# A change to a kernel

A Trainium2 kernel in raw Bass. Each change is traced through the code before it is run; then its result is given, and at the end why.

## The inputs

From the reference program:

~~~python
kernel_name = 'mk_gnn_resnorm_d4_gnn_r64_1f97db'
~~~

The reference program's inputs, by name, type and shape:

~~~text
x: float32 [100000, 96]
src: int32 [50000]
dst: int32 [50000]
edge_weight1: float32 [50000, 1]
L1_gnn_W: float32 [96, 96]
L1_gnn_b: float32 [96]
L1_gnn_prelu_a: float32 [1]
L2_gnn_w2: float32 [2, 96, 96]
L2_gnn_b2: float32 [96]
L2_gnn_w3: float32 [3, 96, 96]
L2_gnn_b3: float32 [96]
L2_gnn_w4: float32 [4, 96, 96]
L2_gnn_b4: float32 [96]
L2_gnn_attn_w: float32 [288, 3]
L2_gnn_attn_b: float32 [3]
L2_gnn_fus_w: float32 [288, 96]
L2_gnn_fus_b: float32 [96]
L2_gnn_bn_gamma: float32 [96]
L2_gnn_bn_beta: float32 [96]
L3_gnn_W_l0: float32 [1, 96]
L3_gnn_b_l0: float32 [96]
L3_gnn_W_l1: float32 [96, 96]
L3_gnn_b_l1: float32 [96]
L3_gnn_W00: float32 [96, 96]
L3_gnn_b00: float32 [96]
L3_gnn_W01: float32 [96, 96]
L3_gnn_b01: float32 [96]
L3_gnn_W10: float32 [96, 96]
L3_gnn_b10: float32 [96]
L3_gnn_W11: float32 [96, 96]
L3_gnn_b11: float32 [96]
~~~

## The kernel

This version passes the check below. Parts that the changes do not touch are left out, as marked.

~~~python
from contextlib import ExitStack
import concourse.bass as bass
from concourse import mybir
P = 128
C = 96
WIDE = C + 4
MIX = 3 * C + 4
GROUP = 14
QUADS = ((0, 4), (4, 4), (8, 4), (12, 2))
# ... lines 10 to 15 stand in the diff
LN_EPS = 1e-5
BN_EPS = 1e-5
ALU = mybir.AluOpType
ACT = mybir.ActivationFunctionType
F32 = mybir.dt.float32
BF16 = mybir.dt.bfloat16
I32 = mybir.dt.int32
AX_X = mybir.AxisListType.X
class Order:
    def __init__(self, eng, sem):
        self.eng, self.sem, self.count, self.per = eng, sem, 0, None
    def step(self, ins):
        ins.then_inc(self.sem, 1)
        self.count = self.count + 1
    def wait(self):
        self.eng.wait_ge(self.sem, self.count)
def loop(eng, n, body, order=None):
# ... lines 33 to 44 left out
def spread(ap, n):
    return ap.unsqueeze(2).to_broadcast([P, ap.shape[1], n])
class Phase:
    def __init__(self, nc, name, sems):
        self.nc, self.name, self.names = nc, name, sems
    def __enter__(self):
        self.stack = ExitStack()
        self.sems = {s: self.nc.alloc_semaphore(f"{self.name}_{s}") for s in self.names}
        return self
    def sbuf(self, name, shape, dtype=F32):
        return self.stack.enter_context(self.nc.sbuf_tensor(f"{self.name}_{name}", shape, dtype))
    def psum(self, name, shape, dtype=F32):
        return self.stack.enter_context(self.nc.psum_tensor(f"{self.name}_{name}", shape, dtype))
    def block(self):
        return self.stack.enter_context(self.nc.Block())
# ... lines 60 to 64 left out
def constants(nc, k):
    with Phase(nc, "const", ["made", "loaded"]) as ph:
        made, loaded = ph.sems["made"], ph.sems["loaded"]
        block = ph.block()
        @block.gpsimd
        def _(pool):
# ... lines 71 to 78 left out
            def keep(ap, op, base, cm, step, n, fill):
                nc.gpsimd.affine_select(out=ap, in_=ap, compare_op=op, fill=fill, base=base,
                                        pattern=[[step, n]], channel_multiplier=cm).then_inc(made, 1)
# ... lines 82 to 85 left out
def sort_edges(nc, k, name, fields, table, fills=None, maps=None):
    L, E, W = k.L, k.E, len(fields)
    inner, outer = L.bit_length() - 1, (P * L).bit_length() - 1
    full, rem = E // L, E % L
    sems = ["filled", "loaded", "own", "shown", "turned", "copied", "sorted", "stored"]
    with Phase(nc, name, sems + (fills.SEMS if fills else []) + (maps.SEMS if maps else [])) as ph:
# ... lines 92 to 106 left out
        block = ph.block()
# ... lines 108 to 129 left out
            def _(pool):
                if fills:
                    fills.pool(ph, pool)
                if maps:
                    maps.pool(ph, pool)
# ... lines 135 to 205 left out
        def _(pe):
            for n in range(turns):
                rows = across if n % 2 else along
                pe.wait_ge(s["shown"], n + 1)
                for w in range(W):
                    for c in range(L // P):
                        ins = nc.tensor.transpose(turned[w][:, c * P:(c + 1) * P], rows[:, w, c * P:(c + 1) * P],
                                                  k.ident[:, :])
                ins.then_inc(s["turned"], 1)
        @block.scalar
        def _(act):
            for n in range(turns):
                into = along if n % 2 else across
                act.wait_ge(s["turned"], n + 1)
                for w in range(1, W):
                    ins = nc.scalar.activation(into[:, w, :], turned[w][:, 0:L], ACT.Copy)
                ins.then_inc(s["copied"], 1)
class MapScatter:
    SEMS = ["map_made", "map_scattered"]
    def __init__(self, nc, k, side, nodes):
        self.nc, self.k, self.side = nc, k, side
        self.node_map = nodes.rearrange("n (m two) -> (n m) two", two=2)
    def buffers(self, ph):
        self.entry = ph.sbuf("entry", [P, self.k.T, 2])
    def pool(self, ph, pool):
        nc, k, side = self.nc, self.k, self.side
        made, scattered = ph.sems["map_made"], ph.sems["map_scattered"]
        nc.gpsimd.tensor_copy(self.entry[:, :, 0], k.edge_row[:, :]).then_inc(made, 1)
        nc.gpsimd.tensor_copy(self.entry[:, :, 1], side.degree[:, :]).then_inc(made, 1)
        pool.wait_ge(made, 2)
        pool.nop(nofuse=True)
        for t in range(k.T):
            pool.indirect_dma_start(
                out=self.node_map, out_offset=bass.IndirectOffsetOnAxis(ap=side.map_end[:, t:t + 1], axis=0),
                in_=self.entry[:, t, :], in_offset=None, bounds_check=k.N * (WIDE // 2) - 1, oob_is_err=False).then_inc(scattered, 16)
        pool.wait_ge(scattered, 16 * k.T)
class Side:
    def __init__(self, name, stack, nc, T):
        def sb(what, shape, dtype=F32):
            return stack.enter_context(nc.sbuf_tensor(f"{name}_{what}", shape, dtype))
        self.name = name
# ... lines 247 to 252 stand in the diff
        self.carries = sb("carries", [P, P])
        self.is_end = sb("is_end", [P, T])
        self.fix_row = sb("fix_row", [P, 1], I32)
        self.fix_node = sb("fix_node", [P, 1], I32)
        self.fix_degree = sb("fix_degree", [P, 1])
        self.met = sb("met", [P, T, 4])
def load_side(nc, k, side, table, map_slot, weight=None):
    T = k.T
    names = ["loaded", "own", "shown", "spread", "counted", "carried"]
    with Phase(nc, f"load_{side.name}", names) as ph:
        s = ph.sems
        other = ph.sbuf("other", [P, T])
        after = ph.sbuf("after", [P, 1])
# ... lines 266 to 274 left out
        carried = ph.psum("carried", [P, 1])
        rows = [table[w, 0:k.EP].rearrange("(p t) -> p t", p=P) for w in range(2 if weight is None else 3)]
        n_loaded = 16 * (len(rows) + 1)
        block = ph.block()
        @block.sync
        def _(sp):
            sp.dma_start(side.key[:, :], rows[0]).then_inc(s["loaded"], 16)
            sp.dma_start(other[:, :], rows[1]).then_inc(s["loaded"], 16)
            if weight is not None:
                sp.dma_start(weight[:, :], rows[2]).then_inc(s["loaded"], 16)
# ... lines 285 to 289 left out
        def _(dve):
# ... lines 291 to 293 left out
            own.step(nc.vector.memset(side.joins[:, 0:1], 0.0))
            dve.wait_ge(s["loaded"], n_loaded)
            dve.sem_inc(s["shown"], 1)
            own.step(nc.vector.tensor_copy(side.other[:, :], other[:, :]))
            own.step(nc.vector.tensor_tensor(side.joins[:, 1:T], side.key[:, 1:T], side.key[:, 0:T - 1], ALU.is_equal))
            own.step(nc.vector.tensor_tensor(ends[:, 0:T - 1], side.key[:, 0:T - 1], side.key[:, 1:T], ALU.not_equal))
# ... lines 300 to 305 stand in the diff
            own.step(nc.vector.tensor_scalar(side.carries[:, :], spread_key[:, :], side.key[:, T - 1:T], None, ALU.is_equal))
            own.wait()
            own.step(nc.vector.tensor_tensor(side.carries[:, :], side.carries[:, :], k.later[:, 0, :], ALU.mult))
            own.wait()
            dve.sem_inc(s["counted"], 1)
            own.step(nc.vector.tensor_scalar(closed[:, :], length[:, :], float(T), None, ALU.is_lt))
# ... lines 312 to 337 left out
            dve.wait_ge(s["carried"], 1)
# ... lines 339 to 345 left out
        def _(pe):
            pe.wait_ge(s["shown"], 1)
            nc.tensor.transpose(spread_key[:, :], side.key[:, 0:1].to_broadcast([P, P]), k.ident[:, :])\
              .then_inc(s["spread"], 1)
            pe.wait_ge(s["counted"], 1)
            nc.tensor.matmul(carried[:, :], side.carries[:, :], counts[:, T - 1:T], start=True, stop=True)\
              .then_inc(s["carried"], 1)
# ... lines 353 to 357 left out
        block = ph.block()
        @block.gpsimd
        def _(pool):
            maps.pool(ph, pool)
        @block.sync
        def _(sp):
            features.sync_setup(ph, sp)
            for b in range(2 * pairs):
                features.store(ph, sp, b, b % 2)
            features.sync_end(ph, sp)
        @block.vector
        def _(dve):
            features.vector_setup(ph, dve)
            for b in range(2 * pairs):
                features.vector(ph, dve, b)
        @block.scalar
        def _(act):
            features.scalar_setup(ph, act)
            for b in range(2 * pairs):
                features.scalar(ph, act, b)
        @block.tensor
        def _(pe):
            features.tensor_setup(ph, pe)
            for b in range(2 * pairs):
                features.tensor(ph, pe, b)
def edge_pass(nc, k, name, side, finish, table, index, weight=None, added=None, scale=None, fix_scale=None,
              meets=None, jobs=()):
    batches = k.T // EDGE
    sets = 1 if jobs else 2
    lag = 2 if jobs else 0
    sems = ["own", "joined", "weighed", "chained", "copied", "tail", "carried", "fixed", "fix_added", "met", "rooted",
            "inverted"]
    sems += [f"gathered{h}" for h in range(RAW)] + [f"features{w}" for w in range(WORK)] + finish.SEMS
    width = table.shape[1]
    with Phase(nc, name, sems + [n for job in jobs for n in job.SEMS]) as ph:
        s = ph.sems
        raw_rows = ph.sbuf("raw", [P, RAW, EDGE, width])
        raw = raw_rows[:, :, :, 0:C]
        rows = ph.sbuf("rows", [P, WORK, EDGE, C])
        sums = ph.sbuf("sums", [P, WORK, EDGE, C])
        tail = ph.sbuf("tail", [P, C])
        fix = ph.sbuf("fix", [P, C])
# ... lines 400 to 406 left out
        total = [ph.psum(f"total{n}", [P, 512])[:, 0:4 * C].rearrange("p (n c) -> p n c", c=C)
                 for n in range(sets * len(PARTS))]
# ... lines 409 to 413 left out
        ph.edge = dict(side=side, sums=sums, total=total, scale=scale, batches=batches, sets=sets,
                       tail=tail, fix=fix, carried=carried, fix_scale=fix_scale)
# ... lines 416 to 418 left out
        block = ph.block()
        def arrived(eng, b):
            eng.wait_ge(s[f"gathered{b % RAW}"], (b // RAW + 1) * (16 * EDGE))
# ... lines 422 to 524 left out
        def _(pe):
# ... lines 526 to 532 left out
            pe.wait_ge(s["copied"], batches * len(PARTS))
            pe.wait_ge(s["tail"], 1)
            nc.tensor.matmul(carried, side.carries[:, :], tail[:, :], start=True, stop=True)\
              .then_inc(s["carried"], 1)
            finish.tensor_end(ph, pe)
        @block.scalar
        def _(act):
            def take_root(b):
                act.wait_ge(s["met"], 2 * b + 2)
                nc.scalar.activation(root[:, b % WORK, :], degree[:, b % WORK, :], ACT.Sqrt).then_inc(s["rooted"], 1)
# ... lines 543 to 547 left out
            for b in range(batches):
# ... lines 549 to 553 left out
                else:
                    arrived(act, b)
                    if meets is not None:
                        if b + lag < batches:
                            take_root(b + lag)
                        act.wait_ge(s["inverted"], b + 1)
                if b >= WORK:
                    act.wait_ge(s["chained"], (b - WORK + 1) * STEPS)
                for q, (g0, n) in enumerate(PARTS):
                    if added is not None:
                        ins = nc.scalar.activation(rows[:, w, g0:g0 + n, :], raw[:, h, g0:g0 + n, :], ACT.Relu)
                    else:
                        for g in range(g0, g0 + n):
                            t = b * EDGE + g
                            ins = nc.scalar.activation(rows[:, w, g, :], raw[:, h, g, :], ACT.Copy,
                                                       scale=weight[:, t:t + 1])
                    ins.then_inc(s["weighed"], 1)
# ... lines 571 to 575 left out
            if jobs:
                finish.scalar(ph, act, batches - 1)
            act.wait_ge(s["chained"], batches * STEPS)
            nc.scalar.activation(tail[:, :], bridge, ACT.Copy).then_inc(s["tail"], 1)
            act.wait_ge(s["carried"], 1)
            if fix_scale is None:
                nc.scalar.activation(fix[:, :], carried, ACT.Copy).then_inc(s["fixed"], 1)
# ... lines 583 to 588 stand in the diff
    normed, scaled_by_act, eps_value = False, False, LN_EPS
    width, lag, tail = C, 1, 1
    also = None
    def __init__(self, nc, k, tag, dense, batches, inputs, out, scatter=None):
        self.nc, self.k, self.tag, self.dense = nc, k, tag, dense
        self.first, self.count = batches[0], batches[1] - batches[0]
        self.inputs, self.out, self.scatter = inputs, out, scatter
# ... lines 596 to 598 left out
        self.SEMS = [f"{tag}_{s}" for s in ("setup", "own", "filled", "ready", "spare") + tuple(self.signals)]
# ... lines 600 to 604 left out
    def sb(self, ph, name, shape):
        return ph.sbuf(f"{self.tag}_{name}", shape)
# ... lines 607 to 613 left out
        self.wide_rows = self.sb(ph, "rows", [P, self.DEPTH, self.GROUP, self.width])
        self.rows = self.wide_rows[:, :, :, 0:C]
# ... lines 616 to 618 left out
                self.sb(ph, n, [P, 2, self.GROUP]) for n in ("total", "spread", "root", "inverse"))
# ... lines 620 to 624 left out
        for name, table in self.inputs:
            sp.dma_start(self.tiles[name][:, m, :, :], self.view(table, i)).then_inc(self.sem(ph, f"loaded{m}"), 16)
    def landed(self, ph, eng, i):
        eng.wait_ge(self.sem(ph, f"loaded{i % self.DEPTH}"), (i // self.DEPTH + 1) * 16 * len(self.inputs))
    def made(self, ph, eng, i):
        eng.wait_ge(self.sem(ph, "ready"), i + 1)
    def what(self, i):
        return self.wide_rows[:, i % self.DEPTH, :, :]
    def store(self, ph, sp, i):
        if self.out is None:
            return
        rows, stored = self.what(i), self.sem(ph, f"stored{i % self.DEPTH}")
        self.made(ph, sp, i)
        start = (self.first + i) * self.GROUP * P
        if self.dense and start + self.GROUP * P > self.out.shape[0]:
            left = max(self.out.shape[0] - start, 0)
            full, rem = left // self.GROUP, left % self.GROUP
            if full:
                sp.dma_start(self.out[start:start + full * self.GROUP, :].rearrange("(p g) c -> p g c", g=self.GROUP),
                             rows[0:full]).then_inc(stored, 16)
            if rem:
                sp.dma_start(self.out[start + full * self.GROUP:, :].rearrange("(p g) c -> p g c", p=1),
                             rows[full:full + 1, 0:rem, :]).then_inc(stored, 16)
# ... lines 648 to 668 left out
    def sync(self, ph, sp, q):
        if q >= 0 and q % 2 == 0:
            i = q // 2
            if i + self.LEAD < self.count:
                self.load(ph, sp, i + self.LEAD)
            if 0 <= i - self.lag < self.count:
                self.store(ph, sp, i - self.lag)
# ... lines 676 to 684 left out
        side, table, bound = self.scatter
        m = i % self.DEPTH
        self.made(ph, pool, i)
        pool.nop(nofuse=True)
# ... lines 689 to 694 left out
    def pool_end(self, ph, pool):
        for i in range(max(0, self.count - self.DEPTH), self.count):
            pool.wait_ge(self.sem(ph, f"scattered{i % self.DEPTH}"), 16 * self.GROUP * (i // self.DEPTH + 1))
# ... lines 698 to 703 left out
        self.own = Order(dve, self.sem(ph, "own"))
# ... lines 705 to 734 left out
            dve.wait_ge(self.sem(ph, "rooted"), i + 1)
            if i >= 2:
                dve.wait_ge(self.sem(ph, "ready"), i - 1)
            nc.vector.reciprocal(self.inverse[:, i % 2, :], self.root[:, i % 2, :]).then_inc(self.sem(ph, "inverted"), 1)
            if not self.scaled_by_act:
                dve.wait_ge(self.sem(ph, "inverted"), i + 1)
                dve.wait_ge(self.sem(ph, "squared"), i + 1)
                nc.vector.tensor_tensor(rows, rows, spread(self.inverse[:, i % 2, :], C), ALU.mult)\
                  .then_inc(self.sem(ph, "ready"), 1)
# ... lines 744 to 749 left out
            act.wait_ge(self.sem(ph, "inverted"), h + 1)
# ... lines 751 to 754 left out
            ins.then_inc(self.sem(ph, "ready"), 1)
# ... lines 756 to 765 left out
                    act.wait_ge(self.sem(ph, "ready"), i - 1)
                nc.scalar.activation(self.root[:, i % 2, :], self.spread[:, i % 2, :], ACT.Sqrt,
                                     bias=self.eps[:, 0:1], scale=1.0 / C).then_inc(self.sem(ph, "rooted"), 1)
    def vector_setup(self, ph, dve): pass
    def vector(self, ph, dve, q): pass
    def vector_end(self, ph, dve): pass
    def scalar_setup(self, ph, act): pass
    def scalar(self, ph, act, q): pass
# ... lines 774 to 777 left out
    def __init__(self, nc, k, tag, dense, batches, x, out, sums=None, skip=None, scatter=None, banks=2, turned_by_act=False):
        self.sums, self.skip, self.banks, self.turned_by_act = sums, skip, banks, turned_by_act
        inputs = [("x", x)] + [(n, t) for n, t in (("sums", sums), ("skip", skip)) if t is not None]
        super().__init__(nc, k, tag, dense, batches, inputs, out, scatter)
# ... lines 782 to 784 left out
        self.given = self.x_rows if self.sums is None else self.tiles["sums"]
# ... lines 786 to 801 left out
        into, what = self.turned_rows[0:C, q % 2, :, :], self.turned[q % self.banks][:, :, :]
        if act:
            self.nc.scalar.activation(into, what, ACT.Copy).then_inc(self.sem(ph, "copied"), 1)
        else:
            self.nc.vector.tensor_copy(into, what).then_inc(self.sem(ph, "copied"), 1)
    def add(self, ph, dve, i):
        if self.sums is not None and 0 <= i < self.count:
            m = i % self.DEPTH
            self.landed(ph, dve, i)
            self.nc.vector.tensor_tensor(self.given[:, m, :, :], self.given[:, m, :, :], self.x_rows[:, m, :, :],
                                         ALU.add).then_inc(self.sem(ph, "summed"), 1)
# ... lines 813 to 821 left out
                pe.wait_ge(self.sem(ph, "copied"), a - self.banks + 1)
# ... lines 823 to 826 left out
    def multiply(self, ph, pe, q, left, weights):
        if q >= self.banks:
            pe.wait_ge(self.sem(ph, "taken"), q - self.banks + 1)
        for j in range(4):
            ins = self.nc.tensor.matmul(self.product[q % self.banks][:, j, :], left[:, q % 2, j, :], weights,
                                        start=True, stop=True)
        ins.then_inc(self.sem(ph, "product"), 1)
# ... lines 834 to 836 left out
    def __init__(self, nc, k, tag, dense, batches, x, sources, out, sums=None, skip=None, scatter=None, banks=2,
                 turned_by_act=False, also=None):
        self.normed, self.sources, self.also = skip is not None, sources, also
        super().__init__(nc, k, tag, dense, batches, x, out, sums, skip, scatter, banks, turned_by_act)
    def buffers(self, ph):
        self.linear_buffers(ph)
        self.w0, self.c0 = self.sb(ph, "w0", [C, C]), self.sb(ph, "c0", [C, 1])
        self.w1 = self.sb(ph, "w1", [C + 1, C])
        self.hidden_rows = self.sb(ph, "hidden_rows", [C + 1, 2, 4, P])
        self.hidden = [ph.psum(f"{self.tag}_hidden{n}", [C, 4, P]) for n in range(self.banks)]
# ... lines 847 to 901 left out
            pe.wait_ge(self.sem(ph, "copied"), h + 1)
# ... lines 903 to 911 left out
    normed, width, after_turn = True, WIDE, "product"
    def __init__(self, nc, k, tag, dense, batches, x, W, b, slope, out, sums=None, scatter=None, turned_by_act=False):
        self.W, self.b, self.slope = W, b, slope
        super().__init__(nc, k, tag, dense, batches, x, out, sums, None, scatter, 2, turned_by_act)
# ... lines 916 to 920 left out
            self.scaled = self.sb(ph, "scaled", [P, self.GROUP, C])
# ... lines 922 to 978 left out
    def scalar(self, ph, act, q):
        if self.turned_by_act:
            self.copy(ph, act, q + 2, True)
        self.scalar_norm(ph, act, q)
# ... lines 983 to 988 left out
            pe.wait_ge(self.sem(ph, "copied"), q + 1)
# ... lines 990 to 992 left out
    def __init__(self, nc, k, tag, dense, batches, sources, out, part_in=None, part_out=False, gram=None, turns=1,
                 scatter=None, copies=("act",)):
        self.sources = [(f"term{power}", table, power) for power, table in sources]
        self.part_in, self.part_out, self.gram, self.turns, self.copies = part_in, part_out, gram, turns, copies
# ... lines 997 to 1000 left out
        self.width, self.lag, self.tail = WIDE, 2 if part_out else 3, 3 if part_out else 6
# ... lines 1002 to 1032 left out
            sp.wait_ge(self.sem(ph, "ready"), i + 1)
# ... lines 1034 to 1084 left out
                dve.wait_ge(self.sem(ph, "ready"), i - 1)
# ... lines 1086 to 1123 left out
            dve.sem_inc(self.sem(ph, "ready"), 1)
# ... lines 1125 to 1146 left out
                    act.wait_ge(self.sem(ph, "ready"), i - slots + 1)
# ... lines 1148 to 1199 left out
            pe.wait_ge(self.sem(ph, "ready"), i + 1)
# ... lines 1201 to 1207 left out
    normed, scaled_by_act, width = True, True, WIDE
    eps_value = LN_EPS / (1.0 + ALPHA / THETA) ** 2
    def __init__(self, nc, k, tag, batches, x, sums, out):
        super().__init__(nc, k, tag, True, batches, [("x", x), ("sums", sums)], out)
    def buffers(self, ph):
        self.row_buffers(ph)
# ... lines 1214 to 1224 left out
            nc.vector.scalar_tensor_tensor(self.rows[:, m, :, :], self.tiles["sums"][:, m, :, :], 1.0 / (THETA + ALPHA),
                                           self.tiles["x"][:, m, :, 0:C], ALU.mult, ALU.add)\
# ... lines 1227 to 1234 left out
    def scalar(self, ph, act, q):
        self.scalar_norm(ph, act, q)
# ... lines 1237 to 1239 left out
    def __init__(self, nc, k, tag, dense, batches, x, mid, out, by_pool=False):
        self.by_pool, self.scaled_by_act = by_pool, by_pool
        super().__init__(nc, k, tag, dense, batches, [("x", x), ("mid", mid)], out)
    def buffers(self, ph):
        self.row_buffers(ph)
        self.mid = self.tiles["mid"][:, :, :, 0:C]
# ... lines 1246 to 1254 left out
                self.nc.gpsimd.tensor_tensor(mid, mid, self.wide(0), ALU.mult).then_inc(self.sem(ph, "scaled"), 1)
# ... lines 1256 to 1264 left out
                nc.vector.tensor_tensor(mid, mid, self.wide(0), ALU.mult).then_inc(self.sem(ph, "scaled"), 1)
            dve.wait_ge(self.sem(ph, "scaled"), i + 1)
# ... lines 1267 to 1275 left out
    def scalar(self, ph, act, q):
        self.scalar_norm(ph, act, q)
# ... lines 1278 to 1281 left out
    batches = k.T // EDGE
    sems = ["kept"] + [f"{s}{h}" for s in ("gathered", "stored") for h in range(RAW)]
    width = table.shape[1]
    with Phase(nc, name, sems + [n for job in jobs for n in job.SEMS]) as ph:
        s = ph.sems
        raw = ph.sbuf("raw", [P, RAW, EDGE, width])
        into = out[0:k.EP, :].rearrange("(p t) c -> p t c", p=P)
# ... lines 1289 to 1319 left out
        def keep(dve, b):
            dve.wait_ge(s[f"gathered{b % RAW}"], (b // RAW + 1) * (16 * EDGE))
            nc.vector.tensor_copy(degree[:, b * EDGE:(b + 1) * EDGE], raw[:, b % RAW, :, C + 1]).then_inc(s["kept"], 1)
# ... lines 1323 to 1370 left out
        def _(pool):
            slots.pool_run(ph, pool)
        run_jobs(block, ph, jobs, steps)
class Finish:
    SEMS = []
    def buffers(self, ph, k): pass
    def sync_start(self, ph, sp): pass
    def sync(self, ph, sp, b): pass
    def pool(self, ph, pool, b): pass
    def pool_end(self, ph, pool): pass
    def vector(self, ph, dve, b): pass
    def tensor(self, ph, pe, b): pass
    def tensor_end(self, ph, pe): pass
    def slot_free(self, ph, eng, b): pass
    def scalar_end(self, ph, act): pass
    def scalar(self, ph, act, b):
        e, s = ph.edge, ph.sems
        self.slot_free(ph, act, b)
        for q, (g0, n) in enumerate(PARTS):
            bank = e["total"][b % e["sets"] * len(PARTS) + q]
            act.wait_ge(s["chained"], b * STEPS + g0 + n + 1)
            if e["scale"] is not None:
                for g in range(g0, g0 + n):
                    ins = self.nc.scalar.activation(e["sums"][:, b % WORK, g, :], bank[:, g - g0, :], ACT.Copy,
                                                    scale=e["scale"][:, b * EDGE + g:b * EDGE + g + 1])
            else:
                ins = self.nc.scalar.activation(e["sums"][:, b % WORK, g0:g0 + n, :], bank[:, 0:n, :], ACT.Copy)
            ins.then_inc(s["copied"], 1)
class Residual:
    SEMS = [f"residual{w}" for w in range(WORK)]
    LEAD = WORK - 1
    def __init__(self, nc, k, rows):
        self.nc, self.batches = nc, k.T // EDGE
        self.rows = rows[0:k.EP, :].rearrange("(p t) c -> p t c", p=P)
    def buffers(self, ph):
        self.res = ph.sbuf("res", [P, WORK, EDGE, C])
    def load(self, ph, sp, b):
        sp.dma_start(self.res[:, b % WORK, :, :], self.rows[:, b * EDGE:(b + 1) * EDGE, :])\
          .then_inc(ph.sems[f"residual{b % WORK}"], 16)
    def sync_start(self, ph, sp):
        for b in range(self.LEAD):
            self.load(ph, sp, b)
# ... lines 1413 to 1438 stand in the diff
            self.residual.buffers(ph)
    def sync_start(self, ph, sp):
        if self.residual:
            self.residual.sync_start(ph, sp)
# ... lines 1443 to 1510 stand in the diff
    def sync_start(self, ph, sp):
# ... lines 1512 to 1522 stand in the diff
    def __init__(self, nc, k, x, out):
        self.nc, self.k, self.x, self.out = nc, k, x, out
    def buffers(self, ph):
        self.rows = ph.sbuf("wide_rows", [P, self.SLOTS, GROUP, WIDE])
        self.last = ph.sbuf("wide_last", [P, GROUP, WIDE])
    def pool(self, ph, pool):
# ... lines 1529 to 1538 left out
    def issue(self, ph, sp):
# ... lines 1540 to 1560 left out
        for into, what in parts:
            sp.dma_start(into, what).then_inc(s["wide_loaded0"], 16)
# ... lines 1563 to 1565 left out
class FillRows:
    SEMS = ["fill_made", "fill_stored"]
    def __init__(self, nc, fills):
        self.nc, self.fills = nc, fills
    def buffers(self, ph):
        self.tiles = []
        for n, (table, values) in enumerate(self.fills):
            rows = table.shape[0] // P
            per = max(d for d in range(1, rows + 1) if rows % d == 0 and d * table.shape[1] <= 4096)
            self.tiles.append((ph.sbuf(f"fill{n}", [P, per, table.shape[1]]), per, rows // per, values))
    def pool(self, ph, pool):
        for tile, per, times, values in self.tiles:
            for c, value in enumerate(values):
                whole = tile[:, :, :] if len(values) == 1 else tile[:, :, c:c + 1]
                self.nc.gpsimd.memset(whole, value).then_inc(ph.sems["fill_made"], 1)
    def issue(self, ph, sp):
        stored = ph.sems["fill_stored"]
# ... lines 1583 to 1592 left out
def prepare(nc, k, src, dst):
    with Phase(nc, "prepare", ["own", "rooted", "degrees"]) as ph:
        s = ph.sems
        T = k.T
# ... lines 1597 to 1624 left out
        def _(act):
            act.wait_ge(s["degrees"], 1)
            nc.scalar.activation(root[:, :], deg[:, :], ACT.Sqrt).then_inc(s["rooted"], 1)
# ... lines 1628 to 1641 left out
def prepare_cheb(nc, k, met):
    with Phase(nc, "prepare_cheb", ["own", "rooted", "degrees"]) as ph:
        s = ph.sems
        T = k.T
# ... lines 1646 to 1665 left out
        def _(act):
            act.wait_ge(s["degrees"], 1)
            nc.scalar.activation(root[:, :, :], deg[:, :, :], ACT.Sqrt).then_inc(s["rooted"], 1)
class Features:
    SEMS = ["f_loaded", "f_turned", "f_relu", "f_product", "f_biased", "f_stored0", "f_stored1"]
    def __init__(self, nc, k, W0, b0, W1, b1, out):
        self.nc, self.k, self.sources = nc, k, (W0, b0, W1, b1)
        self.out = out.rearrange("(p t) c -> p t c", p=P)
        self.pairs = k.T // (2 * GROUP)
# ... lines 1675 to 1741 left out
def fold_weights(nc, k, w, b, attn_w, attn_b, fus_w, fus_b, folded):
# ... lines 1743 to 1748 left out
    with Phase(nc, "fold", ["loaded", "own", "turned", "copied", "combined", "multiplied", "folded"]) as ph:
# ... lines 1750 to 1777 left out
        def _(dve):
# ... lines 1779 to 1787 left out
            for j in range(4):
# ... lines 1789 to 1802 left out
                M = C + 1 if j == 0 else C
# ... lines 1804 to 1811 left out
        def _(pe):
# ... lines 1813 to 1817 left out
            for j in range(4):
# ... lines 1819 to 1822 left out
                M = C + 1 if j == 0 else C
# ... lines 1824 to 1854 left out
        def _(sp):
            with nc.allow_non_contiguous_dma(reason="one column of 96"):
                sp.dma_start(given[:, 0:1], gamma.rearrange("(c o) -> c o", o=1)).then_inc(s["loaded"], 16)
                sp.dma_start(given[:, 1:2], beta.rearrange("(c o) -> c o", o=1)).then_inc(s["loaded"], 16)
            sp.wait_ge(s["loaded"], 32)
# ... lines 1860 to 1891 left out
        def _(act):
            act.wait_ge(s["varied"], 1)
            nc.scalar.activation(root, square, ACT.Sqrt).then_inc(s["rooted"], 1)
        @block.tensor
        def _(pe):
            pe.wait_ge(s["ready"], 1)
            nc.tensor.matmul(wide[:, 0:2 * C], k.ones[0:C, :], diagonal[:, :, :].rearrange("c a n -> c (a n)"),
                             start=True, stop=True).then_inc(s["wide"], 1)
class Resident:
    def __init__(self, nc, stack, N, E):
# ... lines 1902 to 1909 left out
        def sb(what, shape, dtype=F32):
            return stack.enter_context(nc.sbuf_tensor(what, shape, dtype))
# ... lines 1912 to 1934 left out
def graph_layers(nc, out, x, src, dst, edge_weight, W, b, slope, w2, b2, w3, b3, w4, b4, attn_w, attn_b,
                 fus_w, fus_b, gamma, beta, W_l0, b_l0, W_l1, b_l1, W00, b00, W01, b01, W10, b10, W11, b11):
    with ExitStack() as stack:
        k = Resident(nc, stack, x.shape[0], src.shape[0])
        by_src, by_dst = Side("src", stack, nc, k.T), Side("dst", stack, nc, k.T)
        def table(name, rows, cols):
            return nc.dram_tensor(name, (rows, cols), F32, kind="Internal").ap()
        EP, NP = k.EP, k.NP
        ordered_src, ordered_dst = table("edges_by_src", 2, P * k.L), table("edges_by_dst", 3, P * k.L)
        xj, x1, x2 = (table(n, NP, WIDE) for n in ("x_and_map", "x1", "x2"))
        hop_first, hop_a, hop_b, cheb_a, cheb_b = (
# ... lines 1946 to 1951 left out
        fills = FillRows(nc, [(hop_sums, (0.0,))]
                         + [(rows[EP:EP + 2 * P, :], (0.0,)) for rows in (hop_first, hop_a, hop_b, cheb_a, cheb_b)])
        maps_src, maps_dst = MapScatter(nc, k, by_src, xj), MapScatter(nc, k, by_dst, xj)
        sort_edges(nc, k, "sort_src", (src, dst), ordered_src, fills=WidenRows(nc, k, x, xj))
        load_side(nc, k, by_src, ordered_src, 0)
        sort_edges(nc, k, "sort_dst", (dst, src, edge_weight.rearrange("e o -> (e o)")), ordered_dst, fills=fills,
                   maps=maps_src)
# ... lines 1959 to 1975 stand in the diff
        slot_rows(nc, k, "start", StartRows(nc, k, "x1", (0, batches), xj, hop_sums, x1))
        layer = (W, b, slope)
        own_rows(nc, k, "own", x1, k.i_dst, x1_slots, k.own_degree,
                 (GcnRows(nc, k, "base", True, low, x1, *layer, x2, turned_by_act=True),))
        edge_pass(nc, k, "gcn", by_dst, Store(nc, k, hop_a), x1, by_dst.other, weight=k.w_gcn, scale=k.s_gcn,
                  fix_scale=k.fix_gcn[:, 0:1], meets=(ALU.add, 1.0),
                  jobs=(GcnRows(nc, k, "base", True, high, x1, *layer, x2, turned_by_act=True),))
        find_rows(nc, k, "cheb_rows", k.i_cheb, by_dst.met[:, :, 2])
        prepare_cheb(nc, k, by_dst.met)
        slot_rows(nc, k, "gcn_slots", GcnRows(nc, k, "ends", False, slots, x1_slots, *layer, x2_slots, sums=hop_a,
                                              scatter=(by_dst, x2, k.N - 1), turned_by_act=True))
        fold_weights(nc, k, (w2, w3, w4), (b2, b3, b4), attn_w, attn_b, fus_w, fus_b, k.folded)
        def propagate(name, into, table, index, jobs):
            edge_pass(nc, k, name, by_dst, Store(nc, k, into), table, index, weight=k.w_cheb, scale=k.f_cheb,
                      fix_scale=k.f_cheb[:, 0:1], jobs=jobs)
        total, cheb_c = k.sums[:, :], hop_b
        propagate("cheb1", cheb_a, x2, by_dst.other,
# ... lines 1993 to 1999 stand in the diff
        batch_norm(nc, k, gamma, beta)
        slot_rows(nc, k, "cheb_norm", NormRows(nc, k, "x3", True, (0, batches), x2, mid, x3, by_pool=True))
        first, second = (W00, b00, W01, b01), (W10, b10, W11, b11)
        x3_slots, conv_slots, sums1, sums2 = hop_first, hop_a, hop_b, cheb_a
        edge_pass(nc, k, "gine1", by_dst, Store(nc, k, sums1), x3, by_dst.other, added=feats,
                  jobs=(GineRows(nc, k, "conv", True, (0, batches), x3, first, conv, also=(conv_low, low[1])),
# ... lines 2006 to 2033 left out
~~~

## The check

Each version is built for the chip and then run in the instruction-level simulator with its race detector on. The run must end, and the outputs must be finite and agree with the reference within bounds. A version can fail by a data race, a semaphore race, a deadlock, NaN or inf, wrong values, a read of memory that it has not written, or a refusal by the build. The simulator fills memory that was never written with NaN and refuses most reads of bytes that still belong to an earlier tile.

## Change 1, to the kernel above

~~~diff
--- before.py
+++ after.py
@@ -10,6 +10,7 @@
 EDGE, RAW, WORK, AHEAD = 7, 8, 4, 5
 PARTS = ((0, 4), (4, 3))
 STEPS = EDGE + 1
+LINES = 2
 NOWHERE = 1 << 20
 K_HOPS, ALPHA, BETA = 10, 0.1, 0.9
 THETA = BETA ** K_HOPS + ALPHA * sum(BETA ** i for i in range(K_HOPS))
@@ -247,6 +248,7 @@
         self.key = sb("key", [P, T])
         self.other = sb("other", [P, T], I32)
         self.joins = sb("joins", [P, T])
+        self.inner = sb("inner", [P, T])
         self.end = sb("end", [P, T], I32)
         self.map_end = sb("map_end", [P, T], I32)
         self.degree = sb("degree", [P, T])
@@ -300,6 +302,9 @@
             own.step(nc.vector.tensor_tensor(ends[:, T - 1:T], side.key[:, T - 1:T], after[:, :], ALU.not_equal))
             own.step(nc.vector.tensor_scalar(head[:, :], side.key[:, :], side.key[:, 0:1], None, ALU.is_equal))
             own.wait()
+            own.step(nc.vector.tensor_copy(side.inner[:, :], side.joins[:, :]))
+            own.wait()
+            own.step(nc.vector.memset(side.inner[:, :].rearrange("p (b g) -> p b g", g=EDGE)[:, :, 0:1], 0.0))
             own.step(nc.vector.tensor_tensor_scan(counts[:, :], side.joins[:, :], ones[:, :], 0.0, ALU.mult, ALU.add))
             own.step(nc.vector.tensor_reduce(length[:, :], head[:, :], AX_X, ALU.add))
             dve.wait_ge(s["spread"], 1)
@@ -583,6 +588,148 @@
             else:
                 nc.scalar.activation(fix[:, :], carried, ACT.Copy, scale=fix_scale).then_inc(s["fixed"], 1)
             finish.scalar_end(ph, act)
+def hop_pass(nc, k, name, side, finish, table, index, weight, scale, fix_scale, meets=None):
+    batches = k.T // EDGE
+    sems = ["spread", "kept", "weighed", "bridged", "chained", "scaled", "copied", "carried", "fixed", "fix_added", "met",
+            "rooted", "inverted"]
+    sems += [f"gathered{h}" for h in range(RAW)] + finish.SEMS
+    width = table.shape[1]
+    with Phase(nc, name, sems) as ph:
+        s = ph.sems
+        raw_rows = ph.sbuf("raw", [P, RAW, EDGE, width])
+        raw = raw_rows[:, :, :, 0:C]
+        keeps = ph.sbuf("keeps", [P, LINES, C, EDGE])
+        chain = ph.sbuf("chain", [P, LINES, C, EDGE])
+        sums = ph.sbuf("sums", [P, WORK, EDGE, C])
+        fix = ph.sbuf("fix", [P, C])
+        assert batches % LINES == 0
+        rows = [ph.psum(f"rows{n}", [P, 1024])[:, 0:C * EDGE] for n in range(LINES)]
+        factors = [ph.psum(f"factors{n}", [P, 512]) for n in range(2)]
+        weights, scales, carried = factors[0][:, 0:k.T], factors[1][:, 0:k.T], rows[0][:, 0:C]
+        if meets is not None:
+            root = ph.sbuf("root", [P, WORK, EDGE])
+        ph.edge = dict(side=side, sums=sums, fix=fix, batches=batches)
+        finish.buffers(ph, k)
+        block = ph.block()
+        def by_channel(b):
+            return rows[b % LINES].rearrange("p (c t) -> p c t", t=EDGE)
+        def by_column(b):
+            return rows[b % LINES].rearrange("p (t c) -> p t c", c=C)
+        def arrived(eng, b):
+            eng.wait_ge(s[f"gathered{b % RAW}"], (b // RAW + 1) * (16 * EDGE))
+        @block.sync
+        def _(sp):
+            finish.sync_start(ph, sp)
+            for b in range(batches):
+                finish.sync(ph, sp, b)
+        @block.gpsimd
+        def _(pool):
+            def gather(b):
+                if b >= RAW:
+                    pool.wait_ge(s["weighed"], b - RAW + 1)
+                    if meets is not None:
+                        pool.wait_ge(s["met"], b - RAW + 1)
+                    pool.nop(nofuse=True)
+                for g in range(EDGE):
+                    t = b * EDGE + g
+                    pool.indirect_dma_start(
+                        out=raw_rows[:, b % RAW, g, :], out_offset=None, in_=table,
+                        in_offset=bass.IndirectOffsetOnAxis(ap=index[:, t:t + 1], axis=0))\
+                        .then_inc(s[f"gathered{b % RAW}"], 16)
+            for b in range(AHEAD):
+                gather(b)
+            for b in range(batches):
+                if b + AHEAD < batches:
+                    gather(b + AHEAD)
+                finish.pool(ph, pool, b)
+            finish.pool_end(ph, pool)
+        @block.vector
+        def _(dve):
+            def weigh(b):
+                arrived(dve, b)
+                at = slice(b * EDGE, (b + 1) * EDGE)
+                if meets is not None:
+                    dve.wait_ge(s["rooted"], b + 1)
+                    nc.vector.reciprocal(weights[:, at], root[:, b % WORK, :]).then_inc(s["inverted"], 1)
+                    dve.wait_ge(s["inverted"], b + 1)
+                if b >= LINES:
+                    dve.wait_ge(s["copied"], b - LINES + 1)
+                nc.vector.tensor_tensor(by_channel(b).rearrange("p c t -> p t c"), raw[:, b % RAW, :, :],
+                                        spread(weights[:, at], C), ALU.mult).then_inc(s["weighed"], 1)
+            def add(b):
+                w = b % WORK
+                dve.wait_ge(s["scaled"], b + 1)
+                dve.wait_ge(s[f"residual{w}"], (b // WORK + 1) * 16)
+                finish.slot_free(ph, dve, b)
+                nc.vector.tensor_tensor(sums[:, w, :, :], by_column(b), finish.residual.res[:, w, :, :], ALU.add)\
+                  .then_inc(s["copied"], 1)
+            def multiply(b):
+                dve.wait_ge(s["chained"], b + 1)
+                if finish.residual is None:
+                    finish.slot_free(ph, dve, b)
+                    into, done = sums[:, b % WORK, :, :], s["copied"]
+                else:
+                    into, done = by_column(b), s["scaled"]
+                what, by = chain[:, b % LINES, :, :], scales[:, b * EDGE:(b + 1) * EDGE]
+                nc.vector.tensor_tensor(into.rearrange("p t c -> p c t"), what,
+                                        by.unsqueeze(1).to_broadcast([P, C, EDGE]), ALU.mult).then_inc(done, 1)
+            if meets is None:
+                nc.vector.tensor_copy(weights, weight[:, :]).then_inc(s["spread"], 1)
+            nc.vector.tensor_copy(scales, scale[:, :]).then_inc(s["spread"], 1)
+            dve.wait_ge(s["spread"], 1 + (meets is None))
+            for b in range(batches):
+                t = b * EDGE
+                weigh(b)
+                if b and finish.residual is not None:
+                    add(b - 1)
+                dve.wait_ge(s["weighed"], b + 1)
+                if b:
+                    dve.wait_ge(s["chained"], b)
+                    first = by_channel(b)[:, :, 0]
+                    nc.vector.scalar_tensor_tensor(first, chain[:, (b - 1) % LINES, :, EDGE - 1], side.joins[:, t:t + 1],
+                                                   first, ALU.mult, ALU.add).then_inc(s["bridged"], 1)
+                    dve.wait_ge(s["bridged"], b)
+                dve.wait_ge(s["kept"], b + 1)
+                if b >= LINES:
+                    dve.wait_ge(s["copied" if finish.residual is None else "scaled"], b - LINES + 1)
+                def line(tile):
+                    return tile[:, b % LINES, :, :].rearrange("p c t -> p (c t)")
+                nc.vector.tensor_tensor_scan(line(chain), line(keeps), rows[b % LINES], 0.0, ALU.mult, ALU.add)\
+                  .then_inc(s["chained"], 1)
+                multiply(b)
+            if finish.residual is not None:
+                add(batches - 1)
+            if meets is not None:
+                nc.vector.tensor_copy(weight[:, :], weights).then_inc(s["spread"], 1)
+                dve.wait_ge(s["spread"], 2)
+        @block.tensor
+        def _(pe):
+            pe.wait_ge(s["copied"], batches - 1)
+            pe.wait_ge(s["chained"], batches)
+            nc.tensor.matmul(carried, side.carries[:, :], chain[:, (batches - 1) % LINES, :, EDGE - 1],
+                             start=True, stop=True).then_inc(s["carried"], 1)
+        @block.scalar
+        def _(act):
+            def keep(b):
+                if b >= LINES:
+                    act.wait_ge(s["chained"], b - LINES + 1)
+                nc.scalar.activation(keeps[:, b % LINES, :, :],
+                                     side.inner[:, b * EDGE:(b + 1) * EDGE].unsqueeze(1).to_broadcast([P, C, EDGE]),
+                                     ACT.Copy).then_inc(s["kept"], 1)
+            def meet(b):
+                arrived(act, b)
+                if b >= WORK:
+                    act.wait_ge(s["inverted"], b - WORK + 1)
+                nc.scalar.activation(root[:, b % WORK, :], raw_rows[:, b % RAW, :, C + 3], ACT.Sqrt, bias=0.0,
+                                     scale=meets).then_inc(s["rooted"], 1)
+                nc.scalar.activation(side.met[:, b * EDGE:(b + 1) * EDGE, :], raw_rows[:, b % RAW, :, C:WIDE], ACT.Copy)\
+                  .then_inc(s["met"], 1)
+            for b in range(batches):
+                keep(b)
+                if meets is not None:
+                    meet(b)
+            act.wait_ge(s["carried"], 1)
+            nc.scalar.activation(fix[:, :], carried, ACT.Copy, scale=fix_scale).then_inc(s["fixed"], 1)
 class Rows:
     GROUP, DEPTH, LEAD = 8, 4, 2
     signals = ()
@@ -1413,26 +1560,36 @@
     def sync(self, ph, sp, b):
         if b + self.LEAD < self.batches:
             if b:
-                sp.wait_ge(ph.sems["copied"], b * len(PARTS))
+                sp.wait_ge(ph.sems["copied"], b)
             self.load(ph, sp, b + self.LEAD)
-    def vector(self, ph, dve, b):
-        e, s = ph.edge, ph.sems
-        w = b % WORK
-        dve.wait_ge(s[f"residual{w}"], (b // WORK + 1) * 16)
-        for q, (g0, n) in enumerate(PARTS):
-            bank = e["total"][b % e["sets"] * len(PARTS) + q]
-            dve.wait_ge(s["chained"], b * STEPS + g0 + n)
-            for g in range(g0, g0 + n):
-                t = b * EDGE + g
-                ins = self.nc.vector.scalar_tensor_tensor(e["sums"][:, w, g, :], bank[:, g - g0, :],
-                                                          e["scale"][:, t:t + 1], self.res[:, w, g, :],
-                                                          ALU.mult, ALU.add)
-            ins.then_inc(s["copied"], 1)
 class Store(Finish):
-    SEMS = [f"stored{w}" for w in range(WORK)] + Residual.SEMS
-    def __init__(self, nc, k, out, residual=None):
+    SEMS = [f"stored{w}" for w in range(WORK)]
+    residual = None
+    copies = len(PARTS)
+    def __init__(self, nc, k, out):
         self.nc, self.table = nc, out
         self.out = out[0:k.EP, :].rearrange("(p t) c -> p t c", p=P)
+    def sync(self, ph, sp, b):
+        sp.wait_ge(ph.sems["copied"], (b + 1) * self.copies)
+        sp.dma_start(self.out[:, b * EDGE:(b + 1) * EDGE, :], ph.edge["sums"][:, b % WORK, :, :])\
+          .then_inc(ph.sems[f"stored{b % WORK}"], 16)
+    def slot_free(self, ph, eng, b):
+        if b >= WORK:
+            eng.wait_ge(ph.sems[f"stored{b % WORK}"], b // WORK * 16)
+    def pool_end(self, ph, pool):
+        s = ph.sems
+        for w in range(WORK):
+            pool.wait_ge(s[f"stored{w}"], 16 * (ph.edge["batches"] // WORK))
+        pool.wait_ge(s["fixed"], 1)
+        pool.indirect_dma_start(
+            out=self.table, out_offset=bass.IndirectOffsetOnAxis(ap=ph.edge["side"].fix_row[:, 0:1], axis=0),
+            in_=ph.edge["fix"][:, :], in_offset=None, compute_op=ALU.add).then_inc(s["fix_added"], 16)
+        pool.wait_ge(s["fix_added"], 16)
+class StoreHop(Store):
+    SEMS = Store.SEMS + Residual.SEMS
+    copies = 1
+    def __init__(self, nc, k, out, residual=None):
+        super().__init__(nc, k, out)
         self.residual = Residual(nc, k, residual) if residual is not None else None
     def buffers(self, ph, k):
         if self.residual:
@@ -1443,68 +1600,11 @@
     def sync(self, ph, sp, b):
         if self.residual:
             self.residual.sync(ph, sp, b)
-        sp.wait_ge(ph.sems["copied"], (b + 1) * len(PARTS))
-        sp.dma_start(self.out[:, b * EDGE:(b + 1) * EDGE, :], ph.edge["sums"][:, b % WORK, :, :])\
-          .then_inc(ph.sems[f"stored{b % WORK}"], 16)
-    def slot_free(self, ph, eng, b):
-        if b >= WORK:
-            eng.wait_ge(ph.sems[f"stored{b % WORK}"], b // WORK * 16)
-    def vector(self, ph, dve, b):
-        if self.residual:
-            self.slot_free(ph, dve, b)
-            self.residual.vector(ph, dve, b)
-    def scalar(self, ph, act, b):
-        if not self.residual:
-            super().scalar(ph, act, b)
-    def pool_end(self, ph, pool):
-        s = ph.sems
-        for w in range(WORK):
-            pool.wait_ge(s[f"stored{w}"], 16 * (ph.edge["batches"] // WORK))
-        pool.wait_ge(s["fixed"], 1)
-        pool.indirect_dma_start(
-            out=self.table, out_offset=bass.IndirectOffsetOnAxis(ap=ph.edge["side"].fix_row[:, 0:1], axis=0),
-            in_=ph.edge["fix"][:, :], in_offset=None, compute_op=ALU.add).then_inc(s["fix_added"], 16)
-        pool.wait_ge(s["fix_added"], 16)
-class Scatter(Finish):
-    SEMS = [f"scattered{w}" for w in range(WORK)]
-    def __init__(self, nc, k, out):
+        super().sync(ph, sp, b)
+class ScatterHop(Finish):
+    SEMS = [f"scattered{w}" for w in range(WORK)] + Residual.SEMS
+    def __init__(self, nc, k, out, residual):
         self.nc, self.k, self.out = nc, k, out
-    def pool(self, ph, pool, b):
-        s = ph.sems
-        self.ready(ph, pool, b)
-        pool.nop(nofuse=True)
-        for g in range(EDGE):
-            t = b * EDGE + g
-            pool.indirect_dma_start(
-                out=self.out, out_offset=bass.IndirectOffsetOnAxis(ap=ph.edge["side"].end[:, t:t + 1], axis=0),
-                in_=self.rows(ph, b % WORK, g), in_offset=None, bounds_check=self.k.N - 1, oob_is_err=False)\
-                .then_inc(s[f"scattered{b % WORK}"], 16)
-    def ready(self, ph, pool, b):
-        pool.wait_ge(ph.sems["copied"], (b + 1) * len(PARTS))
-    def rows(self, ph, w, g):
-        return ph.edge["sums"][:, w, g, :]
-    def fix_rows(self, ph):
-        return ph.edge["fix"][:, :]
-    def pool_end(self, ph, pool):
-        s = ph.sems
-        for w in range(WORK):
-            pool.wait_ge(s[f"scattered{w}"], 16 * EDGE * (ph.edge["batches"] // WORK))
-        self.fix_ready(ph, pool)
-        pool.indirect_dma_start(
-            out=self.out, out_offset=bass.IndirectOffsetOnAxis(ap=ph.edge["side"].fix_node[:, 0:1], axis=0),
-            in_=self.fix_rows(ph), in_offset=None, compute_op=ALU.add).then_inc(s["fix_added"], 16)
-        pool.wait_ge(s["fix_added"], 16)
-    def fix_ready(self, ph, pool):
-        pool.wait_ge(ph.sems["fixed"], 1)
-    def scatter_free(self, ph, eng, b):
-        if b >= WORK:
-            eng.wait_ge(ph.sems[f"scattered{b % WORK}"], b // WORK * (16 * EDGE))
-    def slot_free(self, ph, eng, b):
-        self.scatter_free(ph, eng, b)
-class ScatterHop(Scatter):
-    SEMS = Scatter.SEMS + Residual.SEMS
-    def __init__(self, nc, k, out, residual):
-        super().__init__(nc, k, out)
         self.residual = Residual(nc, k, residual)
     def buffers(self, ph, k):
         self.residual.buffers(ph)
@@ -1512,11 +1612,28 @@
         self.residual.sync_start(ph, sp)
     def sync(self, ph, sp, b):
         self.residual.sync(ph, sp, b)
-    def vector(self, ph, dve, b):
-        self.slot_free(ph, dve, b)
-        self.residual.vector(ph, dve, b)
-    def scalar(self, ph, act, b):
-        pass
+    def pool(self, ph, pool, b):
+        s = ph.sems
+        pool.wait_ge(s["copied"], b + 1)
+        pool.nop(nofuse=True)
+        for g in range(EDGE):
+            t = b * EDGE + g
+            pool.indirect_dma_start(
+                out=self.out, out_offset=bass.IndirectOffsetOnAxis(ap=ph.edge["side"].end[:, t:t + 1], axis=0),
+                in_=ph.edge["sums"][:, b % WORK, g, :], in_offset=None, bounds_check=self.k.N - 1, oob_is_err=False)\
+                .then_inc(s[f"scattered{b % WORK}"], 16)
+    def pool_end(self, ph, pool):
+        s = ph.sems
+        for w in range(WORK):
+            pool.wait_ge(s[f"scattered{w}"], 16 * EDGE * (ph.edge["batches"] // WORK))
+        pool.wait_ge(s["fixed"], 1)
+        pool.indirect_dma_start(
+            out=self.out, out_offset=bass.IndirectOffsetOnAxis(ap=ph.edge["side"].fix_node[:, 0:1], axis=0),
+            in_=ph.edge["fix"][:, :], in_offset=None, compute_op=ALU.add).then_inc(s["fix_added"], 16)
+        pool.wait_ge(s["fix_added"], 16)
+    def slot_free(self, ph, eng, b):
+        if b >= WORK:
+            eng.wait_ge(ph.sems[f"scattered{b % WORK}"], b // WORK * (16 * EDGE))
 class WidenRows:
     SLOTS = 3
     SEMS = ["wide_made", "wide_loaded0", "wide_loaded1", "wide_loaded2", "wide_stored0", "wide_stored1", "wide_stored2"]
@@ -1959,17 +2076,16 @@
         load_side(nc, k, by_dst, ordered_dst, 1, k.edge_weight)
         map_and_features(nc, k, maps_dst, Features(nc, k, W_l0, b_l0, W_l1, b_l1, feats))
         prepare(nc, k, by_src, by_dst)
-        def hop(name, into, table, n, scale, index=k.i_hop, **more):
-            edge_pass(nc, k, name, by_src, into, table, index, weight=k.w_hop, scale=scale,
-                      fix_scale=k.fix_hop[:, n:n + 1], **more)
-        hop("hop_first", Store(nc, k, hop_first), xj, 1, k.s_first, by_src.other, meets=(ALU.max, BETA ** -2))
+        def hop(name, into, table, n, scale, index=k.i_hop, meets=None):
+            hop_pass(nc, k, name, by_src, into, table, index, k.w_hop, scale, k.fix_hop[:, n:n + 1], meets)
+        hop("hop_first", StoreHop(nc, k, hop_first), xj, 1, k.s_first, by_src.other, BETA ** -2)
         find_rows(nc, k, "hop_rows", k.i_hop, by_src.met[:, :, 0])
-        hop("hop_second", Store(nc, k, hop_a, hop_first), hop_first, 2, k.s_second)
+        hop("hop_second", StoreHop(nc, k, hop_a, hop_first), hop_first, 2, k.s_second)
         assert K_HOPS % 2 == 0
         with nc.Fori(0, (K_HOPS - 4) // 2):
-            hop("hop_odd", Store(nc, k, hop_b, hop_first), hop_a, 0, k.s_hop)
-            hop("hop_even", Store(nc, k, hop_a, hop_first), hop_b, 0, k.s_hop)
-        hop("hop_ninth", Store(nc, k, hop_b, hop_first), hop_a, 0, k.s_hop)
+            hop("hop_odd", StoreHop(nc, k, hop_b, hop_first), hop_a, 0, k.s_hop)
+            hop("hop_even", StoreHop(nc, k, hop_a, hop_first), hop_b, 0, k.s_hop)
+        hop("hop_ninth", StoreHop(nc, k, hop_b, hop_first), hop_a, 0, k.s_hop)
         hop("hop_last", ScatterHop(nc, k, hop_sums, hop_first), hop_b, 0, k.s_hop)
         batches, slots = NP // (P * Rows.GROUP), (0, EP // (P * Rows.GROUP))
         low, high = (0, batches // 2), (batches // 2, batches)
@@ -1993,7 +2109,7 @@
                   (ChebRows(nc, k, "base", True, low, [(0, x2)], mid, gram=(total, True)),))
         propagate("cheb2", cheb_b, cheb_a, k.i_cheb,
                   (ChebRows(nc, k, "base", True, high, [(0, x2)], mid, gram=(total, False)),))
-        propagate("cheb3", cheb_c, cheb_b, k.i_cheb, ())
+        hop_pass(nc, k, "cheb3", by_dst, StoreHop(nc, k, cheb_c), cheb_b, k.i_cheb, k.w_cheb, k.f_cheb, k.f_cheb[:, 0:1])
         sources = [(0, x2_slots), (1, cheb_a), (2, cheb_b), (3, cheb_c)]
         slot_rows(nc, k, "cheb_slots", ChebRows(nc, k, "ends", False, slots, sources, mid_slots, gram=(total, False), turns=2,
                                                 scatter=(by_dst, mid, k.N - 1), copies=("act", "dve", "act", "dve")))
~~~

### Trace

1. Hunks in order.
- `LINES = 2`: new constant.
- `Side.inner` [P, T]: new resident SBUF tile.
- `load_side`: copy of `joins` into `inner`, then a memset of every 7th column; semaphore `own`.
- `hop_pass`: new phase. SBUF `raw`, `keeps`, `chain`, `sums`, `fix`, `root`. PSUM `rows0/1` ([P,1024]) and `factors0/1` ([P,512]); `carried` aliases `rows[0][:, 0:C]`. New semaphores `spread, kept, bridged, scaled`.
- `Residual.sync` waits `copied >= b`; `Residual.vector` is removed. `Store` gets `copies`; `StoreHop` has `copies = 1`.
- `Scatter` is folded into `ScatterHop`, with `copied >= b + 1`.
- The hops and `cheb3` call `hop_pass`; `meets` becomes the scalar `BETA ** -2`.

2. `load_side`. The copy follows an `own.wait()` that covers the writes of `joins`. A second `own.wait()` separates the copy from the memset. The `own.wait()` after `carries` covers the memset. The rearrange with `g=EDGE` needs T to divide by 7; it likely does, as `batches = T // EDGE` is used throughout. Nothing is unordered here.

3. Space and legality. `rows` takes 2 banks each and `factors` 1 each, 6 of 8 in total. All PSUM writes are fp32. `weights` and `scales` need T ≤ 512; T is set in omitted lines.
The Trainium skill, "PSUM — Partial Sum Buffer", allows a VectorE instruction at most one tensor input from PSUM. The count per instruction:
- `weigh`: `raw` SBUF, `weights` PSUM.
- `add`: `rows` PSUM, `res` SBUF.
- `multiply`: `chain` SBUF, `scales` PSUM.
- bridge: `chain` SBUF, `first` PSUM, scalar SBUF.
- scan: `keeps` SBUF, `rows` PSUM.

Each has one. The scan reads 672 fp32 across two banks, which is a read, not a matmul output. The matmul writes 96 columns in one bank, with `start=True`.

4. Vector order with a residual: weigh(b), add(b-1), bridge(b), scan(b), multiply(b).
- b=0: weigh writes rows0, `weighed`=1. The scan waits `weighed>=1` and `kept>=1`, then `chained`=1. `multiply` waits `chained>=1` and writes rows0 by column, `scaled`=1.
- b=1: weigh writes rows1. add(0) waits `scaled>=1`, reads rows0, `copied`=1. The bridge waits `weighed>=2` and `chained>=1`, reads chain slot 0 and updates rows1. The scan waits `bridged>=1`.
- b=2: weigh overwrites rows0 after `copied>=1`, so add(0) has finished reading. The scan overwrites chain slot 0. Its readers were multiply(0), covered by `scaled>=1`, and bridge(1), covered by `bridged>=2`.

Every wait refers to an instruction issued earlier on the engine or to an independent producer.

5. Vector order without a residual. `multiply(b)` writes `sums` and increments `copied`. Does weigh(2) overwrite rows0 while scan(0) reads it? It waits `copied>=1`, and multiply(0) itself waited `chained>=1`; the question closes. `weights[:, at]` is written by the reciprocal and read after `inverted >= b+1`. The final copy `weight <- weights` follows the last `inverted` wait, and `spread>=2` holds the engine until it lands. `spread` takes 1 from `scales` and 1 from this copy, so the count agrees.

6. Scalar against vector.
- keep(b) overwrites `keeps` slot b%2 after `chained >= b-1`, that is scan(b-2).
- meet(b) overwrites `root` slot b%4 after `inverted >= b-3`.
- Cycle test at b=2: keep(2) needs scan(0), which needs only keep(0) and meet(0). weigh(2) needs meet(2), which comes after keep(2). No cycle arises.
- At b=4, meet needs `inverted>=1`, long met.

7. `raw` reuse. gather(b) for b≥8 waits `weighed >= b-7` and `met >= b-7`. The Sqrt also reads raw slot b%8. weigh(b-8) waited `rooted`, so `weighed` covers it. `met` takes one increment per batch here, which matches.
In `ScatterHop` the pool issues gather(b+5) and then waits `copied >= b+1`. add(b) follows weigh(b+1), whose gather is already issued. gather(b+5) needs weigh(b-3). add(4) waits `scattered0 >= 112`, the seven scatters of batch 0, which needed only `copied>=1`. This runs through.

8. Sync. At b=0 the engine loads residual 3 into slot 3 and stores batch 0 after `copied>=1`. At b=1 it waits `copied>=1` and loads residual 4 into slot 0, whose last reader was add(0). add(4) waits `residual0 >= 32` and `stored0 >= 16`. `copied` ends at `batches`, equal to the last store's wait `(b+1)*1`. `Store` keeps `copies = 2` for `edge_pass`. The omitted `edge_pass` lines that call `finish.vector` now reach the empty base method.

9. The closing matmul. It writes `rows[0][:, 0:C]` after `copied >= batches-1` and `chained >= batches`. `batches` is even, so batch B-1 uses rows1 and B-2 uses rows0.
- With a residual, `copied >= B-1` means add(B-2) is done, the last reader of rows0. multiply(B-1) and add(B-1) touch rows1 and `factors1`, which are other banks.
- Without one, it means multiply(B-2) is done, after scan(B-2).

Scalar reads `carried` after `carried>=1`, and no vector instruction touches that bank then. Scalar touches no other PSUM. The tail is unscaled chain, as `bridge` was in the old pass, and is scaled by `fix_scale`.

10. Values of the scan. It runs over (c t). `keeps` is zero at t=0 of each channel, so no state leaks between channels. The bridge adds `joins[t] * chain[prev, :, 6]` to the first column. `joins[:, 0]` is zero and b=0 has no bridge. The result is the segmented sum, then the scale, then the residual: `bank*scale + res` as before. The layout changes from (c t) to (t c) in `multiply`, which reads `chain` and not `rows`, so there is no in-place clash.

11. The `meets` change. The old call was `(ALU.max, BETA ** -2)` on a `degree` tile; how it was applied lies in omitted lines. The new code computes 1/sqrt(β⁻²·d) = β/√d from column C+3, with no max.
Column C+3: `node_map` pairs entry (edge_row, degree), and slot 1 (`by_dst`) occupies C+2 and C+3, so this is the dst-side degree. A gathered row is the `dst` of an edge, so its degree is at least 1, and a clamp at 1 would change nothing. A plain `max(d, 1.23)` would make no sense as a norm, so a clamp followed by the scaling is the reading that fits; the lines are not printed.
Can d be 0? EP exceeds E by padding, and padded slots gather a row named by a padded `other`. If that row has degree 0, the reciprocal gives inf, which is also copied into `w_hop`, and 0·inf gives NaN in `hop_first`. The padding value and the fill of the map columns in `WidenRows` are left out, so this stays open. `side.met` is written for all four columns before `find_rows` reads column 0.

12. Weighing. The printed synchronisation closes at every step, counts match, and operands obey the one-PSUM-input rule. The open risks are, first, an inf from the dropped max on padded slots (step 11), then a builder refusal of the two-bank scan operand or of `bias=0.0`, on which the Trainium skill does not say enough. None is shown by printed lines. The riskiest new access is the matmul into `carried` over rows0, closed by `pe.wait_ge(s["copied"], batches - 1)` with `assert batches % LINES == 0`. The forecast is a pass, with NaN or inf as the likeliest alternative.

Verdict before the run: it passes the check (chance of passing: 57 in 100).

### Result

The version passed the check. It also gave the right result on a Trainium2 chip.

## Why change 1 passed

A near version failed with a data race:

~~~text
PsumBankConflict: PSUM bank conflict (core 0): PE WRITE(hop_first_factors0) and the earlier DVE READ(hop_first_factors0) both use PSUM bank 4, partitions 0-31, and nothing orders them: the earlier instruction is DVE instruction #1748 and engine PE is only synchronized with DVE instructions through #1747.
Prior Instruction I-9856 : DVE TensorCopy out=[dt.float32@w_hop_set:[[392, 128], [1, 392]]] in=[dt.float32@hop_first_factors0_set:[[512, 128], [1, 392]]]  update:S[hop_first_spread]++1
[cut]
~~~

From that version to this one:

~~~diff
--- before.py
+++ after.py
@@ -603,7 +603,8 @@
         sums = ph.sbuf("sums", [P, WORK, EDGE, C])
         fix = ph.sbuf("fix", [P, C])
+        assert batches % LINES == 0
         rows = [ph.psum(f"rows{n}", [P, 1024])[:, 0:C * EDGE] for n in range(LINES)]
         factors = [ph.psum(f"factors{n}", [P, 512]) for n in range(2)]
-        weights, scales, carried = factors[0][:, 0:k.T], factors[1][:, 0:k.T], factors[0][:, k.T:k.T + C]
+        weights, scales, carried = factors[0][:, 0:k.T], factors[1][:, 0:k.T], rows[0][:, 0:C]
         if meets is not None:
             root = ph.sbuf("root", [P, WORK, EDGE])
@@ -704,5 +705,6 @@
         @block.tensor
         def _(pe):
-            pe.wait_ge(s["copied"], batches)
+            pe.wait_ge(s["copied"], batches - 1)
+            pe.wait_ge(s["chained"], batches)
             nc.tensor.matmul(carried, side.carries[:, :], chain[:, (batches - 1) % LINES, :, EDGE - 1],
                              start=True, stop=True).then_inc(s["carried"], 1)
~~~

The most fragile access is the closing matmul into `carried`, the only TensorE write to PSUM in `hop_pass`. The Trainium skill, "PSUM — Partial Sum Buffer", forbids two engines in one bank × quadrant at once, even on disjoint columns; on a chip this raises `PSUM_COLLISION`.

In the near version `carried` was `factors[0][:, k.T:k.T + C]`: columns 392 to 487 of the bank that holds `weights`. PE waited `copied >= batches`, met by the last `multiply`, instruction #1747. With `meets` set, `tensor_copy(weight[:, :], weights)` follows as #1748 (I-9856) and reads bank 4 with nothing ordering it against the matmul. `edge_pass` in the earlier kernel has no `factors` tiles in its printed lines.

Here `carried = rows[0][:, 0:C]`, a bank the final copy does not touch. `assert batches % LINES == 0` (392 / 7 = 56 batches) puts batch 55 on `rows1` and batch 54 on `rows0`. `pe.wait_ge(s["copied"], batches - 1)` means 55 increments, batches 0 to 54. That covers add(54) with a residual, or multiply(54), which waited on scan(54), without one. The lowered wait no longer covers the last scan, so `pe.wait_ge(s["chained"], batches)` orders the read of `chain`. Moving `carried` removes the reported conflict; the `copied` wait with an even batch count frees the new place, and the `chained` wait orders the operand.

The trace in hindsight. Step 12 overstates one doubt: it is documented that trn2 lets one instruction read several PSUM banks and that an activation takes an immediate bias. Step 9 decided it: parity puts the last batch on `rows1`, and `copied >= batches-1` frees `rows0`. It did not name the final `weight <- weights` copy as a neighbour of the matmul; step 5 checked that copy only against `inverted` and `spread`. That pair broke the near version and is safe here because `factors0` is another bank.

Step 3 left T open; the message gives 392, within 512. Step 11 rested on left-out lines and a guess about the old max; step 8 on unprinted `edge_pass` calls. The pass settles, for these inputs, that no inf from the dropped max reached the outputs, and that the build accepts the two-bank scan operand and `bias=0.0`.

To carry over. When a matmul output is placed in spare columns of a PSUM tile or aliased onto one, list every VectorE and ScalarE access to that bank, including those after the loop and on optional branches, and check that each is either covered by the PE's wait or itself ordered after the matmul.
